# A change to a kernel

A Trainium2 kernel in raw Bass. Each change is traced through the code before it is run; then its result is given, and at the end why.

## The kernel

This version passes the check below. Parts that the changes do not touch are left out, as marked.

~~~python
from contextlib import ExitStack
import numpy as np
import concourse.bass as bass
from concourse import mybir
F32 = mybir.dt.float32
BF16 = mybir.dt.bfloat16
I32 = mybir.dt.int32
ALU = mybir.AluOpType
ACT = mybir.ActivationFunctionType
AX = mybir.AxisListType
P = 128
BATCH = 2
# ... lines 13 to 15 left out
BT = SEQ // P
HEADS = 16
HD = P // HEADS
PARTS = 3
CHUNKS = 4
CT = NT // CHUNKS
# ... lines 22 to 33 left out
HALF = P // 2
# ... lines 35 to 46 left out
class Order:
    def __init__(self, nc, ctx, eng, name):
        self.eng, self.sem, self.n, self.base = eng, nc.alloc_semaphore(name), 0, None
    def done(self, ins):
        self.n += 1
        ins.then_inc(self.sem, 1)
    def settle(self):
        if self.base is None:
            self.eng.wait_ge(self.sem, self.n)
        else:
            self.eng.wait_ge(self.sem, self.base + self.n)
    def step(self, ins):
        self.done(ins)
        self.settle()
# ... lines 61 to 69 left out
def front_phase(nc, S, name, layer, xn, loads=None):
    with nc.cleanup_on_exit(), ExitStack() as ctx:
        sb = lambda n, s, d=F32: ctx.enter_context(nc.sbuf_tensor(f"{name}_{n}", s, d))
        sem = lambda n: nc.alloc_semaphore(f"{name}_{n}")
        W = CT * P
        E = EXPERTS
        first = loads is not None
        stats = sb("stats", [P, NT, 6])
# ... lines 78 to 84 left out
        tp = ctx.enter_context(nc.psum_tensor(f"{name}_tp", [P, 2, 512], F32))
        ps = ctx.enter_context(nc.psum_tensor(f"{name}_ps", [P, 3, 512], F32))
        pv = ctx.enter_context(nc.psum_tensor(f"{name}_pv", [P, 2, 512], F32))
# ... lines 88 to 193 left out
        def _(dve):
# ... lines 195 to 210 left out
            def normalise(c):
                dve.wait_ge(std_ready, c + 1)
                own.step(nc.vector.reciprocal(rstd[:, CT * c:CT * (c + 1)], std[:, CT * c:CT * (c + 1)]))
                for t in range(CT * c, CT * (c + 1)):
                    nc.vector.tensor_scalar(xn[:, t, 0:P], S.x[:, t, :], mv[:, t, 0:1], rstd[:, t:t + 1],
                                            ALU.subtract, ALU.mult).then_inc(xn_ready, 1)
            def divide(j):
# ... lines 218 to 220 left out
                if layer == 0:
                    nc.vector.tensor_tensor(rest[:, j % 3, :], ps[:, j % 3, :], parts[:, j // 2, j % 2, 0, :],
                                            ALU.subtract).then_inc(rest_ready, 1)
# ... lines 224 to 227 left out
            def finish(j):
                dve.wait_ge(mid_ready, j + 1)
                nc.vector.tensor_tensor(parts[:, j // 2, j % 2, 2, :], rest[:, j % 3, :],
                                        parts[:, j // 2, j % 2, 1, :], ALU.subtract).then_inc(split, 1)
            def values(k):
# ... lines 233 to 237 left out
                src = pv[:, k % 2, :].rearrange("p (t h d) -> p h t d", h=HEADS, d=HD)
                if layer == 0:
                    nc.vector.tensor_copy(to, src).then_inc(v_done, 1)
                else:
                    nc.vector.tensor_tensor(to, src, S.bv[:].rearrange("p (h d) -> p h d", h=HEADS).unsqueeze(2)
                                            .to_broadcast([P, HEADS, CT, HD]), ALU.add).then_inc(v_done, 1)
            def route():
                spread = lambda a: a.unsqueeze(2).to_broadcast([P, NT, E])
# ... lines 246 to 255 left out
                nc.vector.tensor_tensor(logit[:], logit[:], spread(mx[:, 0, :]), ALU.subtract).then_inc(shifted, 1)
# ... lines 257 to 261 left out
                nc.vector.tensor_tensor(pick[:], tie[:], spread(mx[:, 2, :]), ALU.is_equal).then_inc(picked, 1)
                own.step(nc.vector.tensor_reduce(mx[:, 3, :], expo[:], AX.X, ALU.add))
                own.step(nc.vector.reciprocal(mx[:, 4, :], mx[:, 3, :]))
                nc.vector.tensor_tensor(xn[:, :, P], mx[:, 1, :], mx[:, 4, :], ALU.mult).then_inc(routed, 1)
                nc.vector.tensor_copy(xn[:, :, P + 1], numbers).then_inc(routed, 1)
# ... lines 267 to 300 left out
            else:
                dve.wait_ge(gated, CHUNKS)
                nc.vector.tensor_tensor(S.logit[:], gp[:, 0:NT * E].rearrange("p (t e) -> p t e", e=E),
                                        S.gate_b[:, 1, :].unsqueeze(1).to_broadcast([P, NT, E]), ALU.add).then_inc(routed, 1)
# ... lines 305 to 307 left out
        def _(pool):
            if first:
                nc.gpsimd.memset(S.vo[:, 1:6, :], 0.0).then_inc(v_cleared, 1)
                pool.wait_ge(weights_loaded, 32)
                nc.gpsimd.tensor_scalar(S.wqk[0][0], S.wqk[0][0], 1.0 / np.sqrt(P), None, ALU.mult).then_inc(scaled, 1)
# ... lines 313 to 320 left out
        def _(sp):
            if first:
# ... lines 323 to 326 left out
                for jj in range(2):
                    sp.dma_start(S.b_still[64 * jj + ROWS:64 * jj + SROWS].rearrange("r b p t -> r (b p) t"),
                                 ones_row[:].unsqueeze(1).to_broadcast([2, 4, SEQ])).then_inc(ones_loaded, 16)
# ... lines 330 to 344 left out
def store_split(eng, S, k, side, rows):
    W = CT * P
    to = S.stack[k // 2, rows, :, side, k % 2 * W:(k % 2 + 1) * W]
    dmas = []
    for at, n in ((0, 3), (3, 2), (5, 1)):
        part = 0 if side else (0, 3, 5).index(at)
        src = S.parts[rows, k, side, part:part + (n if side else 1), :]
        dmas.append(eng.dma_start(to[:, at:at + n, :], src.to_broadcast([rows.stop - rows.start, n, W])))
    return dmas
def load_first_pass(eng, S, causal, q, pr, jj):
    src = S.stack_heads.rearrange("(q pr jj) r (s t) -> pr jj s q r t", pr=2, jj=2, s=2)
    to = slice(64 * jj, 64 * jj + ROWS)
    buf = q % 2
    dmas = [eng.dma_start(dst[to, buf, pr, :], src[pr, jj, s, q]) for s, dst in enumerate((S.a_still, S.a_moving))]
# ... lines 359 to 367 left out
    before = np.cumsum([0] + cost * 3) / total
# ... lines 369 to 392 left out
    to = S.vo[:, batch * (HEADS // QUAD), :]
    return nc.gpsimd.tensor_tensor(to, to, inverses[:], ALU.mult)
def attention_phase(nc, S, name, causal, loads=(), weights=None, sort=False):
# ... lines 396 to 417 left out
    with nc.cleanup_on_exit(), ExitStack() as ctx:
        sb = lambda n, s, d=F32: ctx.enter_context(nc.sbuf_tensor(f"{name}_{n}", s, d))
        sem = lambda n: nc.alloc_semaphore(f"{name}_{n}")
# ... lines 421 to 427 left out
        if weights is not None:
            E = EXPERTS
            tie, pick, left, pick2 = (sb(n, [P, NT, E]) for n in ("tie", "pick", "left", "pick2"))
            mx = sb("mx", [P, 4, NT])
# ... lines 432 to 437 stand in the diff
            sem(n) for n in ("sums_loaded", "rows_moved", "inverted", "inverse_stored", "inverses_loaded", "divided", "biased"))
        mparts = sb("mparts", [2 * BT, 2, 2, P], BF16)
        mbank = ctx.enter_context(nc.psum_tensor(f"{name}_mbank", [P, NM, WIDE], F32))
        ebank = ctx.enter_context(nc.psum_tensor(f"{name}_ebank", [P, NE, 512], F32))
        acc = ctx.enter_context(nc.psum_tensor(f"{name}_acc", [P, 512], F32))
        a_loaded = [sem(f"a_loaded{pr}") for pr in range(2)]
        b_loaded = [sem(f"b_loaded{buf}") for buf in range(2)]
        rows_loaded = [sem(f"rows_loaded{pr}") for pr in range(2)]
        zeroed, late_loaded, m_full, m_empty, combined, part_ready, e_full, p_full, p_empty, acc_empty = (
            sem(n) for n in ("zeroed", "late_loaded", "m_full", "m_empty", "combined", "part_ready",
                             "e_full", "p_full", "p_empty", "acc_empty"))
        if sort:
            W = P + NEAR
            spare = S.xn[:].rearrange("p t c -> p (t c)")
# ... lines 452 to 458 left out
            masks_loaded, masks_ready, masks_stored = (sem(n) for n in ("masks_loaded", "masks_ready", "masks_stored"))
            table_loaded, rel_filled, rows_full, bias_parts, bias_stored, scaled = (
                sem(n) for n in ("table_loaded", "rel_filled", "rows_full", "bias_parts", "bias_stored", "scaled"))
            rows_cleared, expert_loaded, rows_sorted, sorted_loaded = (
                sem(n) for n in ("rows_cleared", "expert_loaded", "rows_sorted", "sorted_loaded"))
# ... lines 464 to 470 left out
        def _(sp):
# ... lines 472 to 475 left out
            def load_b(q, buf):
                for jj in range(2):
                    src = [b_src[jj, s][bass.ds(q, 1)].rearrange("o r pr t -> (o r) pr t") for s in range(2)]
                    for h in range(2):
                        sp.dma_start(S.b_moving[64 * jj:64 * jj + ROWS, buf, h], src[0][:, :, 512 * h:512 * (h + 1)]
                                     ).then_inc(b_loaded[buf], 16)
                    sp.dma_start(S.b_still[64 * jj:64 * jj + ROWS, buf], src[1]).then_inc(b_loaded[buf], 16)
# ... lines 483 to 492 left out
            def load_masks():
                keys = lambda n: mask16[:, 0:1, :].to_broadcast([BT, n, SEQ])
                queries = lambda h: mask16[:, 1:2, 512 * h:512 * (h + 1)].to_broadcast([BT, 2, 512])
                sp.wait_ge(masks_ready, 1)
                for jj in range(2):
                    a, b = (slice(64 * jj + n, 64 * jj + n + BT) for n in (ROWS, SROWS))
                    sp.dma_start(S.a_moving[a].rearrange("r f p t -> r (f p) t"), keys(4)).then_inc(masks_stored, 16)
                    sp.dma_start(S.a_still[a].rearrange("r f p t -> r (f p) t"),
                                 mask16[:, 1:2, :].to_broadcast([BT, 4, SEQ])).then_inc(masks_stored, 16)
# ... lines 502 to 544 left out
            if sort:
# ... lines 546 to 548 left out
                for copy in range(BATCH):
                    sp.dma_start(S.trow.ap()[copy * HEADS:(copy + 1) * HEADS], bparts).then_inc(bias_stored, 16)
# ... lines 551 to 553 left out
        def _(pool):
            def load_late(part):
                for dst, src in loads[part]:
                    pool.dma_start(dst, src).then_inc(late_loaded, 16)
# ... lines 558 to 799 left out
        def _(act):
            nc.scalar.preload_act_table(ACT.Exp)
            if sort:
                act.wait_ge(rows_full, 1)
                nc.scalar.copy(brow, acc[0:HEADS, 0:W]).then_inc(acc_empty, 1)
                act.sem_inc(p_full, NE - 1)
                act.wait_ge(rows_full, 2)
                nc.scalar.copy(bparts[:, 3, :], ebank[0:HEADS, NE - 1, 0:W]).then_inc(p_full, 1)
# ... lines 808 to 817 left out
            def copy_out(n):
# ... lines 819 to 821 left out
                nc.scalar.copy(S.vo[:, q, 512 * h:512 * (h + 1)], acc[:]).then_inc(acc_empty, 1)
# ... lines 823 to 834 left out
        def _(dve):
# ... lines 836 to 840 left out
            def split(index, number, loads, bank, h):
# ... lines 842 to 844 left out
                src = mbank[0:2 * BT, bank, 0:P]
                nc.vector.tensor_copy(mparts[:, h, 0, :], src).then_inc(part_ready, 1)
                dve.wait_ge(part_ready, number)
                nc.vector.tensor_tensor(mparts[:, h, 1, :], src, mparts[:, h, 0, :],
                                        ALU.subtract).then_inc(m_empty, 1)
# ... lines 850 to 852 left out
            def quad(q, loaded, earlier):
                for use, what in enumerate(uses):
# ... lines 855 to 862 left out
                    else:
# ... lines 864 to 868 left out
                        nc.vector.tensor_reduce(to[:, at:at + 1], mbank[:, (index - 1) % NM, 0:right - left],
                                                AX.X, ALU.max, negate=True
# ... lines 871 to 878 left out
            if sort:
# ... lines 880 to 882 left out
                nc.vector.tensor_tensor(brow2, brow, bparts[:, 0, :], ALU.subtract).then_inc(bias_parts, 1)
# ... lines 884 to 886 left out
                nc.vector.tensor_tensor(bparts[:, 2, :], brow2, bparts[:, 1, :], ALU.subtract
                                        ).then_inc(bias_parts, 1)
                dve.wait_ge(late_loaded, 16 * len(loads))
                nc.vector.tensor_copy(S.anti[:], S.anti32[:]).then_inc(scaled, 1)
                nc.vector.tensor_scalar(S.bqk[:, 0:1], S.bqk_raw[:, 0:1], 1.0 / np.sqrt(HD), None, ALU.mult
                                        ).then_inc(scaled, 1)
                nc.vector.tensor_copy(S.bqk[:, 1:2], S.bqk_raw[:, 1:2]).then_inc(scaled, 1)
                nc.vector.tensor_scalar(S.wqk[1][0], S.wqk[1][0], 1.0 / np.sqrt(HD), None, ALU.mult).then_inc(scaled, 1)
                for at, by in ((0, 1.0), (2, 1.0 / GROUP), (4, 1.0), (6, 1.0 / GROUP)):
                    nc.vector.tensor_scalar(S.aff3[:, at:at + 2], S.aff3_raw[:, at:at + 2], by, None, ALU.mult
                                            ).then_inc(scaled, 1)
                for e in range(EXPERTS):
                    nc.vector.memset(S.falling[:, e:e + 1], float(EXPERTS - e)).then_inc(scaled, 1)
                dve.wait_ge(scaled, 8 + EXPERTS)
            if weights is not None:
                own = Order(nc, ctx, dve, f"{name}_dve")
                spread = lambda a: a.unsqueeze(2).to_broadcast([P, NT, E])
                def best(i, src, out):
                    own.step(nc.vector.tensor_reduce(mx[:, i, :], src[:], AX.X, ALU.max))
                    own.step(nc.vector.tensor_tensor(tie[:], src[:], spread(mx[:, i, :]), ALU.is_ge))
                    own.step(nc.vector.tensor_tensor(tie[:], tie[:], S.falling[:].unsqueeze(1).to_broadcast([P, NT, E]),
                                                     ALU.mult))
                    own.step(nc.vector.tensor_reduce(mx[:, i + 1, :], tie[:], AX.X, ALU.max))
                    own.step(nc.vector.tensor_tensor(out[:], tie[:], spread(mx[:, i + 1, :]), ALU.is_equal))
                best(0, S.logit, pick)
                own.step(nc.vector.scalar_tensor_tensor(left[:], pick[:], -3e38, S.logit[:], ALU.mult, ALU.add))
                best(2, left, pick2)
                own.step(nc.vector.tensor_tensor(pick[:], pick[:], pick2[:], ALU.add))
                own.step(nc.vector.tensor_tensor(S.w[:], S.logit[:], pick[:], ALU.mult))
                for i in range(2):
                    part = weights[:, i * blocks * FP4:(i + 1) * blocks * FP4]
                    own.step(fp4_steps(nc, own, part, part, blocks, fp4_tmp))
# ... lines 919 to 927 left out
def experts_and_projection(nc, S, name):
    BETWEEN = [9, 12, 15, 18]
    YB = 6
    with nc.cleanup_on_exit(), ExitStack() as ctx:
        sb = lambda n, s, d=F32: ctx.enter_context(nc.sbuf_tensor(f"{name}_{n}", s, d))
        sem = lambda n: nc.alloc_semaphore(f"{name}_{n}")
# ... lines 934 to 937 left out
        own = sb("own", [P, 3, OUT_W])
        token = sb("token", [P, NB], I32)
# ... lines 940 to 942 left out
        bank = lambda n, k: ctx.enter_context(nc.psum_tensor(f"{name}_{n}", [P, k, 512], F32))
        tp, hp, yp = bank("tp", 1), bank("hp", 2), bank("yp", 1)
        pr = bank("pr", 2)
        (turned, x_ready, h_full, h_done, y_full, raw_ready, y_ready, tokens_ready, summed, w_ready,
         sums_loaded, rows_moved, inverted, inverse_stored, inverses_loaded, divided, product, added) = (
            sem(n) for n in ("turned", "x_ready", "h_full", "h_done", "y_full", "raw_ready", "y_ready",
                             "tokens_ready", "summed", "w_ready", "sums_loaded", "rows_moved", "inverted", "inverse_stored",
                             "inverses_loaded", "divided", "product", "added"))
        sent = [sem(f"sent{i}") for i in range(YB)]
        returned = [sem(f"returned{i}") for i in range(4)]
# ... lines 953 to 957 left out
        def _(pe):
            at = {}
            def turn(b):
                if b >= 1:
                    pe.wait_ge(x_ready, b)
                nc.tensor.transpose(tp[:, 0, 0:P], S.sorted[:, b, 0:P], S.ident[:]).then_inc(turned, 1)
# ... lines 964 to 1016 left out
        def _(dve):
# ... lines 1018 to 1024 left out
            def take(b):
                dve.wait_ge(turned, b + 1)
                if b >= 2:
                    dve.wait_ge(h_full, b - 1)
                nc.vector.tensor_copy(xT[:, b % 2, :], tp[:, 0, 0:P]).then_inc(x_ready, 1)
# ... lines 1030 to 1096 left out
def moe_phase(nc, S, name, w1, b1, w2, b2):
    CH = 512
    CT = CH // P
    NC = TOK // CH
    HB = 3
    PROJECT = [10, 13]
    E = EXPERTS
    pairs = [(c, e) for c in range(NC) for e in range(E)]
    with nc.cleanup_on_exit(), ExitStack() as ctx:
        sb = lambda n, s, d=F32: ctx.enter_context(nc.sbuf_tensor(f"{name}_{n}", s, d))
        sem = lambda n: nc.alloc_semaphore(f"{name}_{n}")
# ... lines 1108 to 1110 left out
        hid = sb("hid", [P, 2, CH])
# ... lines 1112 to 1115 left out
        hp = ctx.enter_context(nc.psum_tensor(f"{name}_hp", [P, HB, 512], F32))
        yp = ctx.enter_context(nc.psum_tensor(f"{name}_yp", [P, 2, 512], F32))
        pr = ctx.enter_context(nc.psum_tensor(f"{name}_pr", [P, 512], F32))
        sums_loaded, rows_moved, inverted, inverse_stored, inverses_loaded, divided, product, projected = (
            sem(n) for n in ("sums_loaded", "rows_moved", "inverted", "inverse_stored", "inverses_loaded", "divided", "product",
                             "projected"))
        NEXT = NC - 1
        stats = sb("stats", [P, NT, 6])
        mv = sb("mv", [P, NT, 2])
        std, rstd, shift = (sb(n, [P, NT]) for n in ("std", "rstd", "shift"))
        eps = sb("eps", [P, 1])
# ... lines 1127 to 1134 stand in the diff
             "b_full", "b_empty", "added"))
        block = ctx.enter_context(nc.Block())
        @block.tensor
        def _(pe):
            def hidden(i):
# ... lines 1140 to 1142 left out
                nc.tensor.matmul(hp[:, i % HB, :], w1[:, e, :], S.xnT[:, c * CH:(c + 1) * CH],
# ... lines 1144 to 1181 left out
        def _(act):
            for i, (c, e) in enumerate(pairs):
# ... lines 1184 to 1191 left out
                if e == 4:
                    act.wait_ge(eps_set, 1)
                    act.wait_ge(var_ready, c)
                    nc.scalar.activation(std[:, part], mv[:, part, 1], ACT.Sqrt, bias=eps[:]).then_inc(std_ready, 1)
                if e >= E - 2:
                    act.wait_ge(shift_ready, c)
                    for t in range(CT * (c - 1) + 2 * (e - E + 2), CT * (c - 1) + 2 * (e - E + 3)):
                        nc.scalar.activation(S.xn[:, t, :], S.x[:, t, :], ACT.Identity, bias=shift[:, t:t + 1],
                                             scale=rstd[:, t:t + 1]).then_inc(xn_ready, 1)
            act.wait_ge(xn_ready, CT * NEXT)
        @block.gpsimd
        def _(pool):
            pool.wait_ge(inverses_loaded, 16 * QUAD)
            pool.wait_ge(rows_moved, 16 * QUAD)
# ... lines 1206 to 1215 stand in the diff
                                        ).then_inc(next_ready, 1)
            pool.wait_ge(next_ready, 2)
        @block.sync
        def _(sp):
# ... lines 1220 to 1233 left out
        def _(dve):
            dve.wait_ge(w_turned, 1)
            nc.vector.tensor_copy(wT[:], gp[:, 0:P]).then_inc(wT_ready, 1)
            dve.wait_ge(sums_loaded, 16)
            nc.vector.reciprocal(inverse[:], S.sums[:]).then_inc(inverted, 1)
# ... lines 1239 to 1251 stand in the diff
                    last.then_inc(var_ready, 1)
                if e == 5:
                    part = slice(CT * c, CT * (c + 1))
                    dve.wait_ge(std_ready, c + 1)
                    own.step(V.reciprocal(rstd[:, part], std[:, part]))
                    V.scalar_tensor_tensor(shift[:, part], mv[:, part, 0], -1.0, rstd[:, part], ALU.mult, ALU.mult
# ... lines 1258 to 1287 stand in the diff
                if (c, e) == (2, 0):
                    dve.wait_ge(projected, len(PROJECT))
                for t in range(CT):
                    if done >= CT:
                        dve.wait_ge(added, done - CT + 1)
# ... lines 1293 to 1295 left out
                    done += 1
# ... lines 1297 to 1303 left out
                if e == E - 1:
                    dve.wait_ge(b_full, c + 1)
                    part = S.x[:, CT * c:CT * (c + 1), :]
                    dve.wait_ge(added, done)
# ... lines 1308 to 1310 left out
                    measure(c - 1, e)
                if c >= 2:
                    quantise(c - 2, e)
            dve.wait_ge(b_empty, NC)
# ... lines 1315 to 1320 stand in the diff
    wide = fp4_wide
    spread = lambda a: a.unsqueeze(2).to_broadcast([P, blocks, FP4])
# ... lines 1323 to 1331 stand in the diff
    shifted = V.tensor_tensor(u, u, magic, ALU.add)
    if out is None:
        return shifted
    own.step(shifted)
    own.step(V.tensor_tensor(u, u, magic, ALU.subtract))
    return V.tensor_tensor(wide(out), wide(u), spread(big), ALU.mult)
def second_phase(nc, S, name):
    F = 352
    FC = [(0, P), (P, P), (2 * P, F - 2 * P)]
# ... lines 1341 to 1343 left out
    HALF = NT * P // 2
    with nc.cleanup_on_exit(), ExitStack() as ctx:
        sb = lambda n, s, d=F32: ctx.enter_context(nc.sbuf_tensor(f"{name}_{n}", s, d))
        sem = lambda n: nc.alloc_semaphore(f"{name}_{n}")
        stats = sb("stats", [P, NT, 6])
# ... lines 1349 to 1367 left out
        wgu = sb("wgu", [P, 2, 3 * P])
        wd = sb("wd", [P, 3, P])
        xq = S.xnT
        xnT = sb("xnT", [P, TOK])
        xqT = sb("xqT", [P, TOK])
        sil = sb("sil", [P, 2, F])
        h = sb("h", [P, 2, G * F])
        hq = sb("hq", [P, 2, G * F])
# ... lines 1376 to 1381 stand in the diff
        tp, lq, yv, kp, po = bank("tp", 2), bank("lq", 2), bank("yv", 1), bank("kp", 1), bank("po", 2)
        gates = (tp, lq)
        back = (yv, kp)
        (eps_set, ones_set, var_ready, std_ready, xn_ready, tp_full, tp_empty, q_full, q_expo, q_relu, q_ready, k_full,
         z_ready, k_expo, k_relu, k_ready, v_full, v_ready, kv_full, kv_taken, state_ready, biased, xu_ready, xq_ready,
         o_full, den_ready, r_ready, y_ready, y_turned, y_copied, product, moved, lifted, x_left,
         gu, siluted, h_ready, rounded, hq_ready, h_turned, h_copied, down, added) = (
            sem(n) for n in (
                "eps_set", "ones_set", "var_ready", "std_ready", "xn_ready", "tp_full", "tp_empty", "q_full", "q_expo",
                "q_relu", "q_ready", "k_full", "z_ready", "k_expo", "k_relu", "k_ready", "v_full", "v_ready",
                "kv_full", "kv_taken", "state_ready", "biased", "xu_ready", "xq_ready", "o_full", "den_ready",
# ... lines 1393 to 1399 stand in the diff
        block = ctx.enter_context(nc.Block())
        @block.tensor
        def _(pe):
            def place_free(what, c):
                i = place[what, c]
                if i >= 2:
                    pe.wait_ge(tp_empty, i - 1)
                return i % 2
            def turn_gate(i):
                b = place_free("w", i)
                for j in range(3):
                    last = nc.tensor.transpose(tp[:, b, tile(j)], wq[:, tile(3 * i + j)], S.ident[:])
                last.then_inc(tp_full, 1)
            def turn_down():
                b = place_free("w", 2)
                for j, (at, w) in enumerate(FC):
                    last = nc.tensor.transpose(tp[0:w, b, tile(j)], wq[:, 6 * P + at:6 * P + at + w], S.ident[:])
                last.then_inc(tp_full, 1)
            def turn_x(c):
                if c == CHUNKS - 1:
                    pe.wait_ge(xn_ready, CT)
                b = place_free("x", c)
                for i in range(CT):
                    last = nc.tensor.transpose(tp[:, b, tile(i)], S.xn[:, CT * c + i, :], S.ident[:])
                last.then_inc(tp_full, 1)
            def turn_xq(c):
                if c >= CHUNKS // 2:
                    pe.wait_ge(xq_ready, 1)
                b = place_free("xq", c)
                for i in range(CT):
                    last = nc.tensor.transpose(tp[:, b, tile(i)], xq[:, tile(CT * c + i)], S.ident[:])
                last.then_inc(tp_full, 1)
            def project(c):
                pe.wait_ge(tp_empty, place["x", c] + 1)
# ... lines 1434 to 1484 left out
            def gate_up(t):
                if t >= 2:
                    pe.wait_ge(h_ready, t - 1)
                for side in range(2):
                    last = nc.tensor.matmul(gates[t % 2][:, side, 0:F], xqT[:, tile(t)], wgu[:, side, 0:F],
                                            start=True, stop=True)
                last.then_inc(gu, 1)
            def turn_h(t):
# ... lines 1493 to 1495 left out
                for j, (at, w) in enumerate(FC):
# ... lines 1497 to 1499 left out
            def project_down(t):
                pe.wait_ge(h_copied, t + 1)
                if t >= 2:
                    pe.wait_ge(added, t - 1)
                for j, (at, w) in enumerate(FC):
# ... lines 1505 to 1513 stand in the diff
                    turn_x(c + 1)
# ... lines 1515 to 1520 stand in the diff
            turn_xq(0)
            turn_xq(1)
            for g in range(NG + 2):
# ... lines 1524 to 1532 left out
                if g == NG:
                    pe.wait_ge(tp_empty, len(order))
# ... lines 1535 to 1548 left out
        def _(act):
            def take(what, c):
                act.wait_ge(tp_full, place[what, c] + 1)
                return place[what, c] % 2
            def deviation(c):
                act.wait_ge(var_ready, 1)
                nc.scalar.activation(std[:, CT * c:CT * (c + 1)], mv[:, CT * c:CT * (c + 1), 1], ACT.Sqrt, bias=eps[:]
                                     ).then_inc(std_ready, 1)
            def take_x(c):
                nc.scalar.copy(xnT[:, chunk(c)], tp[:, take("x", c), :]).then_inc(tp_empty, 1)
# ... lines 1559 to 1571 left out
            def value(c):
                act.wait_ge(v_full, c + 1)
                nc.scalar.copy(v[:, CT * c:CT * (c + 1), 0:P], yv[:, 0, :].rearrange("p (t c) -> p t c", c=P)
                               ).then_inc(v_ready, 1)
            def take_xq(c):
                nc.scalar.copy(xqT[:, chunk(c)], tp[:, take("xq", c), :]).then_inc(tp_empty, 1)
            def take_y(g):
# ... lines 1579 to 1581 left out
                nc.scalar.copy(yT[:, g % 2].rearrange("p t c -> p (t c)"), yv[:, 0, 0:G * P]).then_inc(y_copied, 1)
# ... lines 1583 to 1587 left out
            def take_h(t):
                act.wait_ge(h_turned, t + 1)
                if t >= 2:
                    act.wait_ge(down, t - 1)
                b = back[t % 2]
# ... lines 1593 to 1604 stand in the diff
            for c in range(CHUNKS):
                if c + 1 < CHUNKS:
                    take_x(c + 1)
# ... lines 1608 to 1613 stand in the diff
                if g == NG // 2:
                    take_xq(2)
                    take_xq(3)
                take_y(g)
# ... lines 1618 to 1627 left out
        def _(pool):
            spread = lambda a: a.unsqueeze(2).to_broadcast([P, a.shape[1], FP4])
            for c in range(CHUNKS):
                s = slice(CT * c, CT * (c + 1))
                nc.gpsimd.tensor_tensor(xb[:, s], S.x[:, s], S.b_row[:, 5, :].unsqueeze(1).to_broadcast([P, CT, P]),
                                        ALU.add).then_inc(biased, 1)
            pool.wait_ge(xu_ready, 1)
            nc.gpsimd.tensor_tensor(tmp["u"][:], tmp["u"][:], tmp["magic"][:], ALU.subtract).then_inc(x_left, 1)
            pool.wait_ge(x_left, 1)
            nc.gpsimd.tensor_tensor(fp4_wide(xq[:, HALF:2 * HALF]), fp4_wide(tmp["u"][:]),
                                    spread(tmp["big"][:]), ALU.mult).then_inc(xq_ready, 1)
            for g in range(NG):
                pool.wait_ge(lifted, g + 1)
                u = turns[g % 2]["u"][:]
                nc.gpsimd.tensor_tensor(u, u, turns[g % 2]["magic"][:], ALU.subtract).then_inc(rounded, 1)
# ... lines 1643 to 1645 left out
                nc.gpsimd.tensor_tensor(fp4_wide(hq[:, g % 2, :]), fp4_wide(turns[g % 2]["u"][:]),
                                        spread(turns[g % 2]["big"][:]), ALU.mult).then_inc(hq_ready, 1)
        @block.vector
        def _(dve):
            own = Order(nc, ctx, dve, f"{name}_dve")
# ... lines 1651 to 1656 stand in the diff
                    own.done(V.bn_stats(stats[:, t, :], S.x[:, t, :]))
                own.settle()
                for t in newest:
                    last = V.bn_aggr(mv[:, t, :], stats[:, t, :])
                last.then_inc(var_ready, 1)
            def normalise():
                part = slice(newest[0], NT)
                dve.wait_ge(std_ready, 1)
                own.step(V.reciprocal(rstd[:, part], std[:, part]))
                for t in newest:
                    V.tensor_scalar(S.xn[:, t, :], S.x[:, t, :], mv[:, t, 0:1], rstd[:, t:t + 1],
                                    ALU.subtract, ALU.mult).then_inc(xn_ready, 1)
# ... lines 1669 to 1672 left out
            def key_bias(c):
# ... lines 1674 to 1676 left out
                V.tensor_tensor(z[:, c % 2, :].rearrange("p (t c) -> p t c", c=P),
                                lq[:, 1, :].rearrange("p (t c) -> p t c", c=P),
                                S.b_row[:, 3, :].unsqueeze(1).to_broadcast([P, CT, P]), ALU.add).then_inc(z_ready, 1)
# ... lines 1680 to 1683 left out
            def keys(b):
                dve.wait_ge(kv_full, b + 1)
                own.step(V.tensor_copy(total[:, b:b + 1], kp[:, 0, P:P + 1]))
                own.done(V.tensor_tensor(state[:, b, P:P + HEADS], S.head_of[:],
                                         total[:, b:b + 1].to_broadcast([P, HEADS]), ALU.mult))
# ... lines 1689 to 1691 left out
                own.settle()
                V.tensor_tensor(state[:, b, 0:P], raw[:], S.same_head[:], ALU.mult).then_inc(state_ready, 1)
            src = S.xn[:].rearrange("p t c -> p (t c)")[:, HALF:2 * HALF]
            u, magic, inv, big = (tmp[n][:] for n in ("u", "magic", "inv", "big"))
            spread = lambda a: a.unsqueeze(2).to_broadcast([P, a.shape[1], FP4])
# ... lines 1697 to 1705 stand in the diff
                own.step(V.tensor_scalar(magic, magic, 1.0, 1.5 * 2.0 ** 22, ALU.max, ALU.mult))
            def quantise():
                V.tensor_tensor(u, u, magic, ALU.add).then_inc(xu_ready, 1)
            def average(g):
# ... lines 1710 to 1717 left out
                V.tensor_tensor(y[:, g % 2].rearrange("p t (h d) -> p t h d", d=HD),
                                o[:, :, 0:P].rearrange("p t (h d) -> p t h d", d=HD),
                                rden[:, g % 2].unsqueeze(3).to_broadcast([P, G, HEADS, HD]), ALU.mult
# ... lines 1721 to 1758 left out
            for g in range(NG):
# ... lines 1760 to 1770 left out
                fp4_steps(nc, own, h[:, g % 2, :], None, G * F // FP4, turns[g % 2]).then_inc(lifted, 1)
                dve.wait_ge(lifted, g + 1)
# ... lines 1773 to 1795 left out
def third_phase(nc, S, name, out):
    with nc.cleanup_on_exit(), ExitStack() as ctx:
        sb = lambda n, s, d=F32: ctx.enter_context(nc.sbuf_tensor(f"{name}_{n}", s, d))
        sem = lambda n: nc.alloc_semaphore(f"{name}_{n}")
        W = CT * P
        stats = sb("stats", [P, NT, 6])
# ... lines 1802 to 1822 left out
        bank = lambda n, k: ctx.enter_context(nc.psum_tensor(f"{name}_{n}", [P, k, 512], F32))
        tp, pq, pv = bank("tp", 2), bank("pq", 2), bank("pv", 2)
        pst, pb = bank("pst", 1), bank("pb", 1)
        po, pp, pa = tp, pq, pv
        (var_ready, std_ready, z_ready, tp_full, z_copied, k_copied, pq_full, pq_empty, lin_ready,
         quad_ready, pv_full, pre_ready, hv_ready, moved, side, row_full, row_ready, row_stored, rev_loaded, rev_full,
         bias_ready, a_full, a_ready, st_full, st_ready, o_full, gated_ready, p_full, added, written) = (
            sem(n) for n in ("var_ready", "std_ready", "z_ready", "tp_full", "z_copied", "k_copied", "pq_full",
# ... lines 1831 to 2001 left out
        def _(pool):
# ... lines 2003 to 2005 left out
            for c in range(CHUNKS):
                s = slice(CT * c, CT * (c + 1))
                spread = lambda a: a.unsqueeze(1).to_broadcast([P, CT, P])
# ... lines 2009 to 2202 left out
    S.first_stored = nc.alloc_semaphore(f"first_stored_{layer}")
    S.stored = [nc.alloc_semaphore(f"stored{k}_{layer}") for k in range(CHUNKS)]
    S.first_loaded = [nc.alloc_semaphore(f"first_loaded{pr}_{layer}") for pr in range(2)]
def network(nc, I, out, layers=(0, 1, 2, 3)):
    with ExitStack() as ctx:
        sb = lambda n, s, d=F32: ctx.enter_context(nc.sbuf_tensor(n, s, d))
        S = Store()
        S.x = sb("x", [P, NT, P])
        S.xn = sb("xn", [P, NT, P])
        S.xnT = sb("xnT", [P, TOK])
        S.ident = sb("ident", [P, P])
        S.anti32 = sb("anti32", [P, P])
        S.anti = sb("anti", [P, P], BF16)
        S.b_row = sb("b_row", [P, 6, P])
        S.b2col = sb("b2col", [P, 1])
        S.same_head = sb("same_head", [P, P])
        S.head_of = sb("head_of", [P, HEADS])
        S.wfp = sb("wfp", [P, 6 * P + 352])
        S.bqk_raw = sb("bqk_raw", [P, 2])
        S.bqk = sb("bqk", [P, 2])
        S.wt0 = sb("wt0", [P, 3, P])
        S.wot = sb("wot", [P, 4, P])
        S.gate_w = sb("gate_w", [P, 2, EXPERTS])
        S.gate_b = sb("gate_b", [P, 2, EXPERTS])
        S.falling = sb("falling", [P, EXPERTS])
        S.b1 = sb("b1", [P, EXPERTS])
        S.ranks = sb("ranks", [P, 3 * P + 2 * EXPERTS + NT + NB])
        S.slot = sb("slot", [P, NT], I32)
        S.expert_at = sb("expert_at", [P, NB], I32)
        S.b2_1 = sb("b2_1", [EXPERTS, P])
        S.w_dram = nc.dram_tensor("w_rows", (EXPERTS, TOK), F32).ap()
        S.quad_mask = sb("quad_mask", [P, 2, P])
        S.lin_mask = sb("lin_mask", [P, P])
        S.table3 = sb("table3", [BUCKETS, 2 * P])
        S.rel3 = sb("rel3", [BUCKETS, 1])
        S.wh3 = sb("wh3", [P, 4 * P])
        S.wqk3 = sb("wqk3", [P, P])
        S.wo3 = sb("wo3", [P, 2, P])
        S.bh3 = sb("bh3", [P, HIDDEN])
        S.col3 = sb("col3", [P, 3])
        S.ln3 = sb("ln3", [P, 2])
        S.row3 = sb("row3", [P, 3, P])
        S.aff3_raw = sb("aff3_raw", [P, 8])
        S.aff3 = sb("aff3", [P, 8])
        S.row3_dram = nc.dram_tensor("row3_dram", (1, 2 * P), F32).ap()
        S.bv = S.b_row[:, 2, :]
        stack = nc.dram_tensor("stack", (BATCH, P, NP_, 2, SEQ), BF16)
        S.trow = nc.dram_tensor("trow", (BATCH * HEADS, PARTS + 1, P + NEAR), BF16)
        S.stack = stack.ap()
        S.stack_heads = S.stack.rearrange("b (h d) n s t -> (b h) (d n) (s t)", h=HEADS)
# ... lines 2253 to 2258 left out
        S.hankel = hankel
        first_half = ctx.enter_context(ExitStack())
        early = lambda n, s, d=F32: first_half.enter_context(nc.sbuf_tensor(n, s, d))
        S.vo = early("vo", [P, NQUAD + 1, SEQ])
        S.a_still = early("a_still", [P, 2, 2, SEQ], BF16)
        S.a_moving = early("a_moving", [P, 2, 2, SEQ], BF16)
        S.b_still = early("b_still", [P, 2, 2, SEQ], BF16)
        S.b_moving = early("b_moving", [P, 2, 2, 2, 512], BF16)
        S.wa1 = early("wa1", [P, 3 * P])
        S.inverse_dram = nc.dram_tensor("inverses", (HEADS * SEQ,), F32).ap()
        S.sums = early("sums", [P, P])
        S.heads_out = early("heads_out", [P, 2, P])
        S.sorted_dram = nc.dram_tensor("sorted_rows", (NB * P, ROW), F32).ap()
        S.spread_dram = nc.dram_tensor("spread_rows", (TOK + NB * P, P), F32).ap()
        S.expert_rows = I["expert_rows"]
        S.empty_rows = I["empty_rows"][:, 0:ROW]
        layer0 = ctx.enter_context(ExitStack())
        mine = lambda n, s, d=F32: layer0.enter_context(nc.sbuf_tensor(n, s, d))
        S.xr = mine("xr", [P, NT, ROW])
        S.expert = mine("expert", [P, EXPERTS, ERW])
        S.sorted = mine("sorted", [P, NB, ROW])
        S.wqk = [[S.wt0[:, 0, :], S.wt0[:, 1, :]], [S.wa1[:, 0:P], S.wa1[:, P:2 * P]]]
        S.wv = [S.wt0[:, 2, :], S.wa1[:, 2 * P:3 * P]]
        S.buckets, S.bias_table, S.tile_masks = I["buckets"], I["L1_attn_bias_table"], I["tile_masks"]
# ... lines 2283 to 2292 left out
        S.w1_1 = early("w1_1", [P, EXPERTS, P])
        S.w2_1 = early("w2_1", [P, EXPERTS, 1, P])
        S.logit = early("logit", [P, NT, EXPERTS])
        S.w = early("w", [P, NT, EXPERTS])
        if 1 in layers:
            with nc.cleanup_on_exit(), ExitStack() as both:
                S.parts = both.enter_context(nc.sbuf_tensor("parts", [P, CHUNKS, 2, PARTS, CT * P], BF16))
# ... lines 2300 to 2307 left out
        S.mv3 = sb("mv3", [P, NT, 2])
        S.std3 = sb("std3", [P, 2, NT])
        S.eps3 = sb("eps3", [P, 2])
# ... lines 2311 to 2355 left out
~~~

## The check

Each version is built for the chip and then run in the instruction-level simulator with its race detector on. The run must end, and the outputs must be finite and agree with the reference within bounds. A version can fail by a data race, a semaphore race, a deadlock, NaN or inf, wrong values, a read of memory that it has not written, or a refusal by the build. The simulator fills memory that was never written with NaN and refuses most reads of bytes that still belong to an earlier tile. The race detector takes semaphore waits and drains, with what follows from them, as order. Queue order serves between TensorE's matmuls and transposes, except in the row-tile case below; on another engine it does not order a compute instruction's write after an earlier compute instruction's read, whatever the distance. It also counts as data races, when nothing orders them, two engines on one PSUM bank and 32-partition quadrant, reads included; two matmuls from different row tiles of one tiling mode into one bank and quadrant; and two Pool instructions in which different Q7 cores both read or both write the same 16 partitions, the cores being counted from each operand's start partition. A wait on an engine's compute instruction covers its earlier compute instructions. Most reads of SBUF or PSUM bytes last written under another tensor's name are refused, padding included.

## Change 1, to the kernel above

~~~diff
--- before.py
+++ after.py
@@ -432,6 +432,7 @@
             blocks = weights.shape[1] // FP4 // 2
             fp4_tmp = {n: sb(n, [P, blocks * FP4]) for n in ("u", "magic")}
             fp4_tmp.update({n: sb(n, [P, blocks]) for n in ("inv", "big")})
+            fp4_tmp["tiny"] = sb("tiny", [P, 1])
         inverse = sb("inverse", [P, P])
         inverses = sb("inverses", [P, SEQ])
         sums_loaded, rows_moved, inverted, inverse_stored, inverses_loaded, divided, biased = (
@@ -1127,8 +1128,11 @@
         tmp = [{n: sb(f"{n}{c}", [P, CH]) for n in ("u", "magic")} for c in range(2)]
         for c in range(2):
             tmp[c].update({n: sb(f"{n}{c}", [P, CH // FP4]) for n in ("inv", "big")})
-        eps_set, var_ready, std_ready, shift_ready, xn_ready, lifted, steps_left, next_ready = (
-            sem(n) for n in ("eps_set", "var_ready", "std_ready", "shift_ready", "xn_ready", "lifted", "steps_left", "next_ready"))
+        tiny = sb("tiny", [P, 1])
+        eps_set, var_ready, std_ready, shift_ready, xn_ready, inv_ready, scaled, magic_ready, rounding, next_ready = (
+            sem(n) for n in ("eps_set", "var_ready", "std_ready", "shift_ready", "xn_ready", "inv_ready", "scaled", "magic_ready",
+                             "rounding", "next_ready"))
+        normal = lambda c: fp4_wide(S.xn[:].rearrange("p t c -> p (t c)")[:, c * CH:(c + 1) * CH])
         (w_turned, wT_ready, w_stored, wE_loaded, h_full, h_done, y_full, b_full, b_empty,
          added) = (sem(n) for n in (
              "w_turned", "wT_ready", "w_stored", "wE_loaded", "h_full", "h_done", "y_full",
@@ -1206,10 +1210,15 @@
             divide_heads(nc, S, 1, inverses).then_inc(divided, 1)
             pool.wait_ge(divided, 1)
             for c in range(2):
-                u, magic, big = (tmp[c][n][:] for n in ("u", "magic", "big"))
-                pool.wait_ge(lifted, c + 1)
-                nc.gpsimd.tensor_tensor(u, u, magic, ALU.subtract).then_inc(steps_left, 1)
-                pool.wait_ge(steps_left, c + 1)
+                u, magic, inv, big = (tmp[c][n][:] for n in ("u", "magic", "inv", "big"))
+                pool.wait_ge(inv_ready, c + 1)
+                nc.gpsimd.tensor_tensor(fp4_wide(u), normal(c), inv.unsqueeze(2).to_broadcast([P, CH // FP4, FP4]), ALU.mult
+                                        ).then_inc(scaled, 1)
+                pool.wait_ge(magic_ready, c + 1)
+                nc.gpsimd.tensor_tensor(u, u, magic, ALU.add).then_inc(rounding, 1)
+                pool.wait_ge(rounding, 2 * c + 1)
+                nc.gpsimd.tensor_tensor(u, u, magic, ALU.subtract).then_inc(rounding, 1)
+                pool.wait_ge(rounding, 2 * c + 2)
                 pool.wait_ge(h_full, E * (c + 1))
                 nc.gpsimd.tensor_tensor(fp4_wide(S.xnT[:, c * CH:(c + 1) * CH]), fp4_wide(u),
                                         big.unsqueeze(2).to_broadcast([P, CH // FP4, FP4]), ALU.mult
@@ -1239,13 +1248,14 @@
             own = Order(nc, ctx, dve, f"{name}_dve")
             V = nc.vector
             V.memset(eps[:], LN_EPS).then_inc(eps_set, 1)
+            own.done(V.memset(tiny[:], 1e-12))
             def measure(c, e):
                 if e == 0:
                     dve.wait_ge(b_empty, c + 1)
-                if e < 2:
-                    for t in range(CT * c + 2 * e, CT * c + 2 * e + 2):
-                        own.done(V.bn_stats(stats[:, t, :], S.x[:, t, :]))
-                if e == 2:
+                if e < CT:
+                    t = CT * c + e
+                    own.done(V.bn_stats(stats[:, t, :], S.x[:, t, :]))
+                if e == CT - 1:
                     own.settle()
                     for t in range(CT * c, CT * (c + 1)):
                         last = V.bn_aggr(mv[:, t, :], stats[:, t, :])
@@ -1258,30 +1268,22 @@
                                            ).then_inc(shift_ready, 1)
             def quantise(c, e):
                 u, magic, inv, big = (tmp[c][n][:] for n in ("u", "magic", "inv", "big"))
-                src = fp4_wide(S.xn[:].rearrange("p t c -> p (t c)")[:, c * CH:(c + 1) * CH])
-                spread = inv.unsqueeze(2).to_broadcast([P, CH // FP4, FP4])
+                if e == 0:
+                    dve.wait_ge(xn_ready, CT * (c + 1))
+                    own.done(V.tensor_reduce(big, normal(c), AX.X, ALU.max, apply_absolute_value=True))
                 if e == 1:
-                    dve.wait_ge(xn_ready, CT * (c + 1))
-                    own.done(V.tensor_reduce(big, src, AX.X, ALU.max, apply_absolute_value=True))
+                    own.settle()
+                    own.done(fp4_scale(V, big, tiny))
                 if e == 2:
                     own.settle()
-                    own.done(V.tensor_scalar(big, big, 1.0 / 6.0, 1e-12, ALU.mult, ALU.max))
-                if e == 3:
-                    own.settle()
                     own.step(V.reciprocal(inv, big))
-                    own.done(V.tensor_scalar(inv, inv, 1.0 - 2.0 ** -22, None, ALU.mult))
+                    fp4_nudge(V, inv).then_inc(inv_ready, 1)
                 if e == 4:
-                    own.settle()
-                    own.done(V.tensor_tensor(fp4_wide(u), src, spread, ALU.mult))
+                    dve.wait_ge(scaled, c + 1)
+                    own.done(V.tensor_scalar(magic.bitcast(I32), u.bitcast(I32), 0x7F800000, None, ALU.bitwise_and))
                 if e == 5:
                     own.settle()
-                    own.done(V.tensor_scalar(magic.bitcast(I32), u.bitcast(I32), 0x7F800000, None, ALU.bitwise_and))
-                if e == 6:
-                    own.settle()
-                    own.done(V.tensor_scalar(magic, magic, 1.0, 1.5 * 2.0 ** 22, ALU.max, ALU.mult))
-                if e == 7:
-                    own.settle()
-                    V.tensor_tensor(u, u, magic, ALU.add).then_inc(lifted, 1)
+                    V.tensor_scalar(magic, magic, 1.0, 1.5 * 2.0 ** 22, ALU.max, ALU.mult).then_inc(magic_ready, 1)
             done = 0
             for i, (c, e) in enumerate(pairs):
                 dve.wait_ge(y_full, i + 1)
@@ -1315,6 +1317,10 @@
 FP4 = 16
 def fp4_wide(a):
     return a.rearrange("p (b k) -> p b k", k=FP4)
+def fp4_scale(V, big, tiny):
+    return V.scalar_tensor_tensor(big, big, 1.0 / 6.0, tiny[:, 0:1].to_broadcast([P, big.shape[1]]), ALU.mult, ALU.max)
+def fp4_nudge(V, inv):
+    return V.scalar_tensor_tensor(inv, inv, 1.0 - 2.0 ** -22, inv, ALU.mult, ALU.min)
 def fp4_steps(nc, own, src, out, blocks, tmp):
     V = nc.vector
     n = blocks * FP4
@@ -1323,9 +1329,9 @@
     u, magic = tmp["u"][:, 0:n], tmp["magic"][:, 0:n]
     inv, big = tmp["inv"][:, 0:blocks], tmp["big"][:, 0:blocks]
     own.step(V.tensor_reduce(big, wide(src), AX.X, ALU.max, apply_absolute_value=True))
-    own.step(V.tensor_scalar(big, big, 1.0 / 6.0, 1e-12, ALU.mult, ALU.max))
+    own.step(fp4_scale(V, big, tmp["tiny"]))
     own.step(V.reciprocal(inv, big))
-    own.step(V.tensor_scalar(inv, inv, 1.0 - 2.0 ** -22, None, ALU.mult))
+    own.step(fp4_nudge(V, inv))
     own.step(V.tensor_tensor(wide(u), wide(src), spread(inv), ALU.mult))
     own.step(V.tensor_scalar(magic.bitcast(I32), u.bitcast(I32), 0x7F800000, None, ALU.bitwise_and))
     own.step(V.tensor_scalar(magic, magic, 1.0, 1.5 * 2.0 ** 22, ALU.max, ALU.mult))
@@ -1376,6 +1382,7 @@
         hT = sb("hT", [P, 2, 3, P])
         tmp = {"u": sb("u", [P, HALF]), "magic": sb("magic", [P, HALF])}
         tmp.update({n: sb(n, [P, HALF // FP4]) for n in ("inv", "big")})
+        tmp["tiny"] = sb("tiny", [P, 1])
         turns = [dict(tmp, u=sb(f"u{i}", [P, G * F]), magic=sb(f"magic{i}", [P, G * F]), big=sb(f"big{i}", [P, G * F // FP4]))
                  for i in range(2)]
         bank = lambda n, b: ctx.enter_context(nc.psum_tensor(f"{name}_{n}", [P, b, 512], F32))
@@ -1393,7 +1400,7 @@
                 "r_ready", "y_ready", "y_turned", "y_copied", "product", "moved", "lifted", "x_left", "gate_up", "silu", "h_ready",
                 "rounded", "hq_ready", "h_turned", "h_copied", "down", "added"))
         next_eps, next_var, next_std = sem("next_eps"), sem("next_var"), sem("next_std")
-        order = [("w", 0), ("w", 1), ("w", 2)] + [("x", c) for c in range(CHUNKS)] + [("xq", c) for c in range(CHUNKS)]
+        order = [("x", c) for c in range(CHUNKS)] + [("w", 0), ("w", 1), ("w", 2)] + [("xq", c) for c in range(CHUNKS)]
         place = {what: i for i, what in enumerate(order)}
         chunk = lambda c: slice(c * W, (c + 1) * W)
         tile = lambda t: slice(t * P, (t + 1) * P)
@@ -1505,9 +1512,6 @@
                     last = nc.tensor.matmul(po[:, t % 2, 0:P], hT[0:w, t % 2, j, :], wd[0:w, j, :],
                                             start=j == 0, stop=j == 2)
                 last.then_inc(down, 1)
-            turn_gate(0)
-            turn_gate(1)
-            turn_down()
             turn_x(0)
             for c in range(CHUNKS):
                 if c + 1 < CHUNKS:
@@ -1515,6 +1519,9 @@
                 project(c)
                 if c == 2:
                     keys(0)
+            turn_gate(0)
+            turn_gate(1)
+            turn_down()
             pe.wait_ge(z_ready, CHUNKS)
             pe.wait_ge(q_relu, CHUNKS)
             pe.wait_ge(v_ready, CHUNKS)
@@ -1593,12 +1600,6 @@
                 nc.scalar.copy(hT[0:FC[2][1], t % 2, :, :].rearrange("p j c -> p (j c)"), b[0:FC[2][1], 0, 0:3 * P])
                 nc.scalar.copy(hT[FC[2][1]:P, t % 2, 0:2, :].rearrange("p j c -> p (j c)"), b[FC[2][1]:P, 0, 0:2 * P]
                                ).then_inc(h_copied, 1)
-            for i in range(2):
-                nc.scalar.copy(wgu[:, i, :], tp[:, take("w", i), 0:3 * P]).then_inc(tp_empty, 1)
-            b = take("w", 2)
-            nc.scalar.copy(wd[0:FC[2][1], :, :].rearrange("p j c -> p (j c)"), tp[0:FC[2][1], b, 0:3 * P])
-            nc.scalar.copy(wd[FC[2][1]:P, 0:2, :].rearrange("p j c -> p (j c)"), tp[FC[2][1]:P, b, 0:2 * P]
-                           ).then_inc(tp_empty, 1)
             act.wait_ge(eps_set, 1)
             deviation(CHUNKS - 1)
             take_x(0)
@@ -1608,6 +1609,12 @@
                 query(c)
                 value(c)
                 key(c)
+            for i in range(2):
+                nc.scalar.copy(wgu[:, i, :], tp[:, take("w", i), 0:3 * P]).then_inc(tp_empty, 1)
+            b = take("w", 2)
+            nc.scalar.copy(wd[0:FC[2][1], :, :].rearrange("p j c -> p (j c)"), tp[0:FC[2][1], b, 0:3 * P])
+            nc.scalar.copy(wd[FC[2][1]:P, 0:2, :].rearrange("p j c -> p (j c)"), tp[FC[2][1]:P, b, 0:2 * P]
+                           ).then_inc(tp_empty, 1)
             take_xq(0)
             take_xq(1)
             for g in range(NG):
@@ -1651,6 +1658,7 @@
             V = nc.vector
             V.memset(eps[:], LN_EPS).then_inc(eps_set, 1)
             V.memset(v[:, :, P:P + 1], 1.0).then_inc(ones_set, 1)
+            own.done(V.memset(tmp["tiny"][:], 1e-12))
             newest = range(CT * (CHUNKS - 1), NT)
             def measure():
                 for t in newest:
@@ -1697,9 +1705,9 @@
             def scale():
                 dve.wait_ge(xn_ready, CT)
                 own.step(V.tensor_reduce(big, fp4_wide(src), AX.X, ALU.max, apply_absolute_value=True))
-                own.step(V.tensor_scalar(big, big, 1.0 / 6.0, 1e-12, ALU.mult, ALU.max))
+                own.step(fp4_scale(V, big, tmp["tiny"]))
                 own.step(V.reciprocal(inv, big))
-                own.step(V.tensor_scalar(inv, inv, 1.0 - 2.0 ** -22, None, ALU.mult))
+                own.step(fp4_nudge(V, inv))
             def divide():
                 own.step(V.tensor_tensor(fp4_wide(u), fp4_wide(src), spread(inv), ALU.mult))
                 own.step(V.tensor_scalar(magic.bitcast(I32), u.bitcast(I32), 0x7F800000, None, ALU.bitwise_and))
~~~

### Trace

1. The diff, hunk by hunk.
- Attention: `fp4_tmp["tiny"] = sb("tiny", [P, 1])`, 4 bytes per partition, is allocated.
- MoE allocation: a `tiny` tensor. `lifted` and `steps_left` give way to `inv_ready`, `scaled`, `magic_ready`, `rounding`. `normal(c)` is a view of `S.xn`.
- MoE Pool: it now also does the multiply by `inv` and the add of `magic`.
- MoE Vector: `tiny` memset. `bn_stats` is spread one per `e` for e = 0..3. `quantise` is rescheduled over e = 0..5.
- Helpers `fp4_scale` and `fp4_nudge`; `fp4_steps` uses both, with `tmp["tiny"]`.
- Second phase: `tiny` in `tmp`. The order over `tp` becomes x0..x3, w0..w2, xq0..xq3 on PE and ACT. `tiny` memset. `scale` uses the helpers.

2. New operands. `scalar_tensor_tensor(big, big, 1.0 / 6.0, tiny[:, 0:1].to_broadcast(...), MULT, MAX)` has two SBUF tensor inputs and an immediate. Both tensors span 128 partitions and so start in quadrant 0, so the Trainium skill's different-quadrant rule is not triggered. A stride-0 broadcast of one column is already used in `total[:, b:b + 1].to_broadcast([P, HEADS])`. `fp4_nudge` computes min(inv·(1−2^-22), inv). For positive `inv` that is the first term, the old value. Both forms are legal and equal in value, provided `tiny` holds 1e-12.

3. MoE `tiny`: who writes it before the first read? `own.done(V.memset(tiny[:], 1e-12))` raises the Order count. `measure(c, 3)` calls `own.settle()`, and `quantise(c, 1)` settles again before `fp4_scale`. The write is ordered.

4. MoE Pool and Vector for chunk 0, handled at pairs (2, e).
- e=0 waits `xn_ready` ≥ 4, then reduces.
- e=1 settles and scales.
- e=2 steps the reciprocal, then nudges and raises `inv_ready` to 1.
- Pool waits `inv_ready` ≥ 1 and reads `normal(0)`. ACT's writes are ordered through Vector's `xn_ready` wait. It raises `scaled` to 1.
- Vector at e=4 waits `scaled` ≥ 1 and reads `u` into `magic`. At e=5 it settles and raises `magic_ready` to 1.
- Pool waits for that before it overwrites `u`. Vector's read of `u` was settled before the increment, so the write after read is closed.
- `rounding` goes 1, 2, each followed by a Pool wait for 2·0+1 and 2·0+2. For chunk 1 the waits are 3 and 4.

5. Could Vector's wait on `scaled` close a cycle? Before it, Pool waits `inverses_loaded`, `rows_moved` and its own `divided`; `inverses_loaded`, and `divided` after it, rest on Vector's early `inverted`. For c=1 Pool first clears `h_full` ≥ 8 (with E=8) from chunk 0, long met at pair (3, 4). The printed lines show no cycle.

6. `bn_stats` spread: CT=4, so t = 4c+0..4c+3 over e = 0..3. At e=3 it settles and aggregates, and ACT waits `var_ready` at e=4 of the next chunk index. `std_ready` is waited for at e=5, as before. All four tiles are covered.

7. Second phase `tp` order. PE issues x0, x1 and so on, each with `place_free`: i=2 waits `tp_empty` ≥ 1 and i=3 waits 2. w0 is i=4 and waits 3, w1 waits 4, w2 (i=6) waits 5. ACT copies x0..x3, then w0, w1, w2, in the same sequence. `tp_empty` ≥ 5 needs ACT past `key(3)`, which rests on projections PE has already issued before `turn_gate(0)`. Vector's `z_ready` increment for chunk 3 depends on those projections too. No cycle shows.

8. Who orders `wgu` and `wd` before `gate_up`? `turn_xq(0)` is i=7 and waits `tp_empty` ≥ 6; `turn_xq(1)` is i=8 and waits 7. The seventh increment is on the last `wd` copy, and a wait covers ACT's earlier copies. This holds before the g loop.

9. Second-phase `tiny`: `own.done(V.memset(tmp["tiny"][:], 1e-12))`, then `own.settle()` in `measure()` before `scale()`. `turns` is built with `dict(tmp, ...)` after `tmp["tiny"]` is set, so `fp4_steps` with `turns[g % 2]` finds the written tensor.

10. Attention `tiny`: is it written? The printed Vector code under `if weights is not None:` builds `own`, runs `best`, the `left`, `pick` and `S.w` steps, then `own.step(fp4_steps(nc, own, part, part, blocks, fp4_tmp))`. In `fp4_steps` the second instruction is `own.step(fp4_scale(V, big, tmp["tiny"]))`, which reads `tiny[:, 0:1]`. The only attention hunk is the allocation. No hunk adds a memset there, and the name did not exist before, so an unchanged left-out line would not write it by that name. The MoE and second-phase memsets touch other tensors and run in their own phases.

11. Can the read be harmless? The operand feeds `ALU.max`. The bytes are either never written, hence NaN, or last written under a name from an earlier phase, whose read is refused. Either way it is a read of unwritten or foreign bytes, on every schedule. The call passing `weights` is in lines left out, but the second phase reads `wq` with 6·128+352 = 1120 columns, matching `S.wfp` and `blocks` = 1120 // 16 // 2 = 35. That makes the branch very likely live.

12. Weighing: the MoE and second-phase reorderings close by their waits. The attention `tiny` is read with no writer, and the attention phase precedes both. The forecast is a failure there, as a read of memory not written. The alternative label is NaN on the way, if the simulator reports the value rather than the read.

Verdict before the run: it reads memory that it has not written, or goes out of bounds (chance of passing: 3 in 100).

### Result

The version read memory that it had not written, or went out of bounds.

~~~text
RuntimeError: Attempt to read data for sbuf tensor a1_tiny (id: 115) accessed memory that's potentially conflicting with
  - m0_own (line 933, 
~~~

## Trying a fix

Step 10, with step 11's stale-bytes branch: `a1_tiny` (id 115) fits attention's `sb("tiny", [P, 1])`. Conflicting `m0_own`, with line 933, is the experts phase's tensor; the message is cut there. A repair can write 1e-12 before `fp4_steps`; the other two printed `tiny` tensors have memsets.

~~~diff
--- before.py
+++ after.py
@@ -910,4 +910,5 @@
                     own.step(nc.vector.tensor_reduce(mx[:, i + 1, :], tie[:], AX.X, ALU.max))
                     own.step(nc.vector.tensor_tensor(out[:], tie[:], spread(mx[:, i + 1, :]), ALU.is_equal))
+                own.done(nc.vector.memset(fp4_tmp["tiny"][:], 1e-12))
                 best(0, S.logit, pick)
                 own.step(nc.vector.scalar_tensor_tensor(left[:], pick[:], -3e38, S.logit[:], ALU.mult, ALU.add))
~~~

The memset fills the whole column, raises the count of `own`, and the first `own.step` in `best` waits for it, long before `fp4_scale` reads the column. No space is added, and every later wait of `own` follows its raised count. The remaining risk is a second fault that this read hid: the Pool handshake in the MoE phase, the reordered `tp` turns, or a left-out user of `fp4_steps`. Steps 4 and 7 found their waits closed. Chance of passing: 85 in 100.

The patched version passed the check.

The run confirms the cause and that no second fault was hidden in this check; the patched version was not run on a chip. The patch cures the fault: the operand now holds 1e-12 before its first read. It gives up no part of the change and adds one small instruction, whose completion the first `own.step` in `best` waits for anyway. The same line directly after attention's `own = Order(...)` would serve equally.

## Why change 1 failed

The deciding rule comes from the check's text: most reads of SBUF or PSUM bytes last written under another tensor's name are refused, this one included. Before the change these lines took the floor as the immediate 1e-12 and had no such operand.

A chip would be exposed too (not run). It has no ownership check, and by the code the maximum would take whatever was left there as the floor; wherever that exceeded a block's largest magnitude divided by 6, the scale would be wrong.

The trace in hindsight. The forecast was right, and step 10 decided it by following `fp4_tmp` into `fp4_scale`. Of step 11's alternatives, the message settles on bytes "last written under a name from an earlier phase". It also settles that the `weights` branch was live in the phase named a1, which step 11 could only infer, since the call and the tie between `wq` and `S.wfp` are left out. Step 5's "with E=8" is likewise an assumption, because the value of `EXPERTS` is not printed. The recounted waits hold: 3, 4 and 5 for w0 to w2, and 6 and 7 for xq0 and xq1.

To carry over. When a change replaces an immediate in a shared helper with a constant tensor, list every caller's allocation of that tensor and find an ordered write to each one before the helper's first read.
